# Embedding gather, pairwise and cubic field interactions, and a three-layer top network

A Trainium2 kernel in raw Bass, and a series of changes to it. Each change is traced through the code, then its result is given.

The pool engine gathers embedding rows for sixteen 32-sample units into four slots of `rows`, and the tensor engine transposes each half unit into PSUM bank 0 or 6. The scalar and vector engines turn that into fields (`xx`) and pair products (`prod`), and `t_group` multiplies the two into banks 2 to 5, from where `copy_t` moves the results to `t_sb`. In parallel the weights are multiplied, folded on the vector engine and transposed into `coef`, which `contract` applies to each block of units in bank 1. `copy_acc`, `sum_z` and `copy_z` reduce a block, and `l1`, `l2` and `l3` run the top network on chunks of 128 samples. Every order between engines is a counted semaphore, so most waits name a position in another engine's fixed program.

## The inputs

The reference program's inputs, by name, type and shape:

~~~text
dense_ctx: float32 [512, 16]
ids: int32 [512, 32]
tbl_0: float32 [125000, 64]
tbl_1: float32 [125000, 64]
tbl_2: float32 [125000, 64]
tbl_3: float32 [1250, 64]
tbl_4: float32 [1000, 64]
tbl_5: float32 [12500, 64]
tbl_6: float32 [12500, 64]
tbl_7: float32 [12500, 64]
tbl_8: float32 [1250, 64]
tbl_9: float32 [1250, 64]
tbl_10: float32 [1000, 64]
tbl_11: float32 [1250, 64]
tbl_12: float32 [1250, 64]
tbl_13: float32 [1000, 64]
tbl_14: float32 [1250, 64]
tbl_15: float32 [1250, 64]
tbl_16: float32 [1000, 64]
tbl_17: float32 [1250, 64]
tbl_18: float32 [1250, 64]
tbl_19: float32 [1000, 64]
tbl_20: float32 [1250, 64]
tbl_21: float32 [1250, 64]
tbl_22: float32 [1250, 64]
tbl_23: float32 [1250, 64]
tbl_24: float32 [1250, 64]
tbl_25: float32 [12500, 64]
tbl_26: float32 [1250, 64]
tbl_27: float32 [12500, 64]
tbl_28: float32 [12500, 64]
tbl_29: float32 [1250, 64]
tbl_30: float32 [12500, 64]
tbl_31: float32 [1250, 64]
W_top1: float32 [272, 512]
b_top1: float32 [512]
W_top2: float32 [512, 256]
b_top2: float32 [256]
W_top3: float32 [256, 1]
L0_rec_W0: float32 [128, 1024]
L0_rec_b0: float32 [128]
L0_rec_W1: float32 [128, 4096]
L0_rec_b1: float32 [128]
~~~

## The kernel

This version passes the check below.

~~~python
import concourse.bass as bass
from concourse import mybir
from contextlib import ExitStack
import numpy as np
B = 512
M = 32
D = 64
O = 128
HALF = M // 2
SHIFTS = 4
LAST = 4
QUART = HALF // 2
GRAM = QUART
OUTER, INNER, SQUARE, NEXT = 0, 16, 24, 32
NEAR = QUART * (QUART + 1) // 2
FAR = HALF
PAIRS = NEAR + 2 * FAR
COLS = PAIRS + GRAM + 1
VCOLS = NEAR + 1 + FAR
WIDE_Z = HALF + QUART
NEAR_X, FAR_X = QUART * WIDE_Z, QUART * HALF
UNIT = 32
SUB = UNIT // 2
GROUP = 8
UNITS = 4
CHUNK = UNIT * UNITS
CHUNKS = B // CHUNK
ALL = CHUNKS * UNITS
PER_GATHER = 128 // M
TILES = UNIT // PER_GATHER
NARROW = 1
BLOCKS = [(u, 2) for u in range(0, ALL - 2, 2)] + [(ALL - 2, 1), (ALL - 1, 1)]
TOP1, TOP2 = 512, 256
DENSE = 16
BANK = 512
W1_PARTS = (0, 2, 8, 16, 24, 32)
def build(nc, table, ids, base, w1t, w0p, w0x, w0g, cin_b, top1, top1d, top2, top3, b_top, dense, out):
    F32, I32 = mybir.dt.float32, mybir.dt.int32
    ALU, ACT = mybir.AluOpType, mybir.ActivationFunctionType
    with ExitStack() as ctx:
        def sb(name, cols, dt=F32):
            return ctx.enter_context(nc.sbuf_tensor(name, [128, cols], dt))
        def sem(name):
            return ctx.enter_context(nc.semaphore(name))
        def at(t, col, dims, part=0, parts=128):
            row = t[:, :].ap[0][0]
            return bass.AP(t[:, :].tensor, part * row + col, [[row, parts]] + dims)
        t_sb = sb("t_sb", 2 * COLS * CHUNK)
        coef = sb("coef", M * (NEAR_X + FAR_X))
        coef_t_at = COLS * CHUNK
        rows = sb("rows", UNITS * TILES * D)
        prod = [sb(f"prod{n}", SUB // 2 * 4 * COLS) for n in range(4)]
        xx = [sb(f"xx{n}", SUB * M) for n in range(2)]
        w1_sb = sb("w1_sb", M * O)
        w0g_sb = sb("w0g_sb", GRAM * O)
        ident = sb("ident", 128)
        stack = [sb(f"stack{n}", UNIT * n) for n in (1, 2)]
        acc_sb = [sb(f"acc_sb{n}", 2 * O) for n in range(2)]
        hid1 = [sb(f"hid1_{n}", TOP1) for n in range(2)]
        hid2 = [sb(f"hid2_{n}", TOP2) for n in range(2)]
        y_sb = sb("y_sb", B)
        cin_bias = sb("cin_bias", 4)
        top_bias = sb("top_bias", 6)
        top3_sb = sb("top3_sb", 2)
        idx = sb("idx", ALL * TILES, I32)
        cross = coef
        far_at = M * NEAR_X
        near_in, far_in = 0, 2 * 4 * (NEAR + 1)
        cross_in = far_in + 2 * 2 * 4 * FAR
        base_in = cross_in + 2 * 4 * QUART * WIDE_Z
        ids_in = base_in + idx.shape[1]
        w0p_at = coef_t_at + 128 * VCOLS
        w0x_at = w0p_at + 2 * 4 * VCOLS
        top1_at, top1d_at = 0, 2 * TOP1
        top2_at = top1d_at + TOP1
        dense_at = top2_at + 4 * TOP2
        z_at = dense_at + B
        psum = ctx.enter_context(nc.psum_tensor("psum", [128, 8 * BANK], F32))
        def bank(n, col=0, cols=BANK, part=0, parts=128):
            return psum[part:part + parts, n * BANK + col:n * BANK + col + cols]
        XT = (0, 6)
        ACC = 1
        TG = 2
        TOP = 7
        Z_BANK = [TOP] * 6 + [XT[0]] * 3
        C_BANKS = (TOP, ACC, TG, TG + 1)
        W_BANKS = (TG, TG + 1, TG + 2, TG + 3, ACC, TOP)
        ids_in_sb = sem("ids_in_sb")
        w0p_in_sb, w0x_in_sb = sem("w0p_in_sb"), sem("w0x_in_sb")
        w1_in_sb = [sem(f"w1_in_sb{n}") for n in range(len(W1_PARTS) - 1)]
        small_in_sb = sem("small_in_sb")
        top_in_sb = sem("top_in_sb")
        w0g_in_sb = sem("w0g_in_sb")
        idx_ready = sem("idx_ready")
        ident_zero, ident_ready = sem("ident_zero"), sem("ident_ready")
        gathered = [[sem(f"gathered{s}_{g}") for g in range(2)] for s in range(UNITS)]
        xt_done = sem("xt_done")
        xx_ready = sem("xx_ready")
        gram_ready = sem("gram_ready")
        prod_ready = sem("prod_ready")
        fills_ready = sem("fills_ready")
        w0_ready = sem("w0_ready")
        bias_ready = sem("bias_ready")
        t_done = sem("t_done")
        t_copied = [sem(f"t_copied{p}") for p in range(2)]
        packed = [sem(f"packed{b}") for b in range(len(BLOCKS))]
        block_done = sem("block_done")
        acc_copied = sem("acc_copied")
        z_done, z_copied = sem("z_done"), sem("z_copied")
        stack_ready = sem("stack_ready")
        u_done = sem("u_done")
        u_copied = sem("u_copied")
        fold_step = sem("fold_step")
        coef_tr = sem("coef_tr")
        coef_ready = [sem(f"coef_ready{n}") for n in range(2)]
        l1_done, l1_ready = sem("l1_done"), sem("l1_ready")
        l2_done, l2_ready = sem("l2_done"), sem("l2_ready")
        l3_done, l3_ready = sem("l3_done"), sem("l3_ready")
        stored = sem("stored")
        SLOTS = [(n, 2) for n in range(0, M, 2)]
        STEPS_W = (("near", 0), ("near", 1), ("far", 0), ("far", 1), ("near", 2), ("near", 3))
        for kind, n in STEPS_W:
            SLOTS += [(QUART * n + x, 2) for x in range(0, QUART, 2)] if kind == "near" else [(HALF * n + x, 4) for x in range(0, HALF, 4)]
        FIRST = M // 2
        V_GROUPS = -(-VCOLS // 4)
        COPIER = [int(n >= 5 and n % 3 == 2) for n in range(V_GROUPS)]
        FOLD_ALL = 12
        TOP_DMAS = 6
        def wait(eng, s, n):
            if n > 0:
                eng.wait_ge(s, n)
        block = ctx.enter_context(nc.Block())
        def t_at(u):
            return u // UNITS % 2 * COLS * CHUNK + u % UNITS * UNIT
        def copier(group, p):
            return int(p == 1 and (group % 2 == 1 if 8 <= group < 4 * (ALL - 1) else group < 8 or group % 4 > 1))
        def copied(n, groups):
            return sum(copier(i, p) == n if i // 4 >= NARROW else p == n == 0 for i in range(groups) for p in range(2))
        def transpose_rows(pe, u, g):
            pe.wait_ge(gathered[u % UNITS][g], 16 * TILES // 2 * (u // UNITS + 1))
            for ready in (xx_ready, prod_ready):
                wait(pe, ready, 2 * (u - 1) + g + 1)
            for t in range(TILES // 4):
                c = (u % UNITS * TILES + TILES // 2 * g + 2 * t) * D
                last = pe.matmul(bank(XT[g], 128 * t, 128), rows[:, c:c + 2 * D], ident[:, :],
                                 is_transpose=True, start=True, stop=True)
            last.then_inc(xt_done, 1)
        def narrow_group(pe, u, v):
            g = v // 2
            p, x0 = prod[2 * (u % 2) + g], g * SUB // 2 * M
            for n in range(GROUP // 2):
                j = GROUP // 2 * (v % 2) + n
                x = x0 + j * M
                for k in range(2):
                    for e in range(2):
                        y = (4 * j + 2 * k + e) * COLS
                        for r in range(2):
                            last = pe.matmul(bank(TG + 2 * (v % 2) + r, n * COLS, COLS, 32 * (2 * e + k), M),
                                             xx[u % 2][D * r:D * (r + 1), x:x + M],
                                             p[D * r:D * (r + 1), y:y + COLS], start=True, stop=True)
            return last
        def wide_group(pe, u, v):
            g = v // 2
            p, x0 = prod[2 * (u % 2) + g], g * SUB // 2 * M
            for n in range(2):
                for i in range(2):
                    j = 4 * (v % 2) + 2 * i + n
                    x, y = x0 + j * M, 4 * j * COLS
                    for k in range(2):
                        for r in range(2):
                            last = pe.matmul(bank(TG + 2 * (v % 2) + r, 2 * n * COLS, 2 * COLS, 32 * (2 * i + k), M),
                                             xx[u % 2][D * r:D * (r + 1), x:x + M],
                                             p[D * r:D * (r + 1), y + 2 * k * COLS:y + 2 * (k + 1) * COLS],
                                             start=True, stop=True)
            return last
        def t_group(pe, u, v):
            if v % 2 == 0:
                pe.wait_ge(gram_ready, 2 * u + v // 2 + 1)
                pe.wait_ge(prod_ready, 2 * u + v // 2 + 1)
            for n in range(2):
                wait(pe, t_copied[n], copied(n, 4 * u + v - 1))
            last = (narrow_group if u < NARROW else wide_group)(pe, u, v)
            last.then_inc(t_done, 1)
        def t_half(pe, u, g):
            t_group(pe, u, 2 * g)
            t_group(pe, u, 2 * g + 1)
        def copy_t(eng, copy, n, u, v):
            if u == UNITS and v < 2:
                eng.wait_ge(coef_tr, V_GROUPS)
            if u >= 2 * UNITS:
                eng.wait_ge(block_done, (u - 2 * UNITS) // 2 + 1)
            eng.wait_ge(t_done, 4 * u + v + 1)
            if u < NARROW:
                src = at(psum, (TG + 2 * (v % 2)) * BANK, [[1, COLS], [BANK, 2], [COLS, GROUP // 2]])
                dst = at(t_sb, t_at(u) + v * GROUP // 2, [[CHUNK, COLS], [SUB, 2], [1, GROUP // 2]])
                copy(dst, src).then_inc(t_copied[n], 1)
            for p in range(2 if u >= NARROW else 0):
                if copier(4 * u + v, p) != n:
                    continue
                for e in range(2):
                    src = at(psum, (TG + 2 * (v % 2)) * BANK + e * COLS, [[1, COLS], [BANK, 2], [2 * COLS, 2]], D * p, D)
                    dst = at(t_sb, t_at(u) + v * GROUP + 4 * p, [[CHUNK, COLS], [2, 2], [1, 2]], D * e, D)
                    last = copy(dst, src)
                last.then_inc(t_copied[n], 1)
        def act_copy_t(act, u, v):
            copy_t(act, lambda o, i: act.activation(o, i, ACT.Copy), 0, u, v)
        def dve_copy_t(dve, u, v):
            copy_t(dve, dve.tensor_copy, 1, u, v)
        def act_xx(act, u, g):
            act.wait_ge(xt_done, 2 * u + g + 1)
            wait(act, t_done, 4 * (u - 2) + 2 * (g + 1))
            x0 = g * SUB // 2 * M
            act.activation(xx[u % 2][:, x0:x0 + SUB // 2 * M], bank(XT[g], 0, SUB // 2 * M), ACT.Copy).then_inc(xx_ready, 1)
        def act_gram(act, u, g):
            act.wait_ge(xx_ready, 2 * u + g + 1)
            wait(act, t_done, 4 * (u - 2) + 2 * (g + 1))
            src = at(xx[u % 2], g * SUB // 2 * M, [[GRAM, 2 * SUB], [1, GRAM]])
            dst = at(prod[2 * (u % 2) + g], PAIRS, [[COLS, 2 * SUB], [1, GRAM]])
            act.activation(dst, src, ACT.Copy).then_inc(gram_ready, 1)
        def products(dve, u, g):
            p, x, x0 = prod[2 * (u % 2) + g], xx[u % 2], g * SUB // 2 * M
            dve.wait_ge(xt_done, 2 * u + g + 1)
            dve.wait_ge(xx_ready, 2 * u + g + 1)
            wait(dve, t_done, 4 * (u - 2) + 2 * (g + 1))
            def pairs(col, out, first, a, second, b):
                return dve.tensor_tensor(at(p, col, out), at(psum, XT[g] * BANK + a, first), at(x, x0 + b, second), ALU.mult)
            pairs(OUTER, [[COLS, 2 * SUB], [4, 4], [1, 4]], [[QUART, 2 * SUB], [1, 4], [0, 4]], 0,
                  [[QUART, 2 * SUB], [0, 4], [1, 4]], 4)
            pairs(INNER, [[COLS, 2 * SUB], [4, 2], [2, 2], [1, 2]], [[QUART, 2 * SUB], [4, 2], [1, 2], [0, 2]], 0,
                  [[QUART, 2 * SUB], [4, 2], [0, 2], [1, 2]], 2)
            pairs(SQUARE, [[COLS, 2 * SUB], [1, QUART]], [[QUART, 2 * SUB], [1, QUART]], 0,
                  [[QUART, 2 * SUB], [1, QUART]], 0)
            pairs(NEXT, [[COLS, 2 * SUB], [1, 4]], [[QUART, 2 * SUB], [2, 4]], 0, [[QUART, 2 * SUB], [2, 4]], 1)
            pairs(NEAR, [[COLS, 2 * SUB], [1, 2 * FAR]], [[HALF, SUB], [1, QUART], [0, QUART]], 0,
                  [[HALF, SUB], [0, QUART], [1, QUART]], QUART).then_inc(prod_ready, 1)
        Z_HALF, Z_QUART = (QUART, 0, 0, 0), (0, HALF, HALF, HALF)
        def w_bank(n):
            return W_BANKS[n % len(W_BANKS)]
        def w_bank_free(pe, n):
            wait(pe, u_copied, n - len(W_BANKS) + 1)
        def pair_products(pe, n):
            x0, count = SLOTS[n]
            w_bank_free(pe, n)
            if n == 0:
                pe.wait_ge(w0_ready, 1)
            for x in range(x0, x0 + count):
                if x in W1_PARTS:
                    pe.wait_ge(w1_in_sb[W1_PARTS.index(x)], 16)
                last = pe.matmul(bank(w_bank(n), (x - x0) * 4 * VCOLS, 4 * VCOLS), w1_sb[:, x * O:(x + 1) * O],
                                 at(t_sb, w0p_at + x // HALF * 4 * VCOLS, [[1, 4 * VCOLS]]), start=True, stop=True)
            last.then_inc(u_done, 1)
        def near_products(pe, n):
            x0, count = SLOTS[n]
            w_bank_free(pe, n)
            if n == FIRST:
                pe.wait_ge(w0_ready, 2)
            for x in range(x0, x0 + count):
                last = pe.matmul(bank(w_bank(n), (x - x0) * NEAR_X, NEAR_X), w1_sb[:, x * O:(x + 1) * O],
                                 at(t_sb, w0x_at + x // QUART * NEAR_X, [[1, NEAR_X]]), start=True, stop=True)
            last.then_inc(u_done, 1)
        def far_products(pe, n):
            x0, count = SLOTS[n]
            w_bank_free(pe, n)
            q = x0 // QUART ^ 1
            for x in range(x0, x0 + count):
                last = pe.matmul(bank(w_bank(n), (x - x0) * FAR_X, FAR_X), w1_sb[:, x * O:(x + 1) * O],
                                 at(t_sb, w0x_at + q * NEAR_X + Z_HALF[q], [[WIDE_Z, QUART], [1, HALF]]), start=True, stop=True)
            last.then_inc(u_done, 1)
        def copy_pairs(act, n):
            act.wait_ge(u_done, n + 1)
            src = at(psum, w_bank(n) * BANK, [[4 * VCOLS, 2], [VCOLS, 4], [1, VCOLS]])
            dst = at(t_sb, coef_t_at + SLOTS[n][0], [[1, 2], [M, 4], [128, VCOLS]])
            act.activation(dst, src, ACT.Copy).then_inc(u_copied, 1)
        def copy_cross(act, n):
            x0, count = SLOTS[n]
            c, size = (x0 * NEAR_X, 2 * NEAR_X) if count == 2 else (far_at + x0 * FAR_X, 4 * FAR_X)
            act.wait_ge(u_done, n + 1)
            act.activation(cross[:, c:c + size], bank(w_bank(n), 0, size), ACT.Copy).then_inc(u_copied, 1)
        def add_cross(dve, col, block, field, dims, src, src_dims):
            dst = coef_t_at + col * 128 + M * block + field
            return dve.tensor_tensor(at(t_sb, dst, dims), at(t_sb, dst, dims), at(cross, src, src_dims), ALU.add)
        def near_parts(q):
            k, e = divmod(q, 2)
            if q in (0, 3):
                return [(0, QUART if q == 0 else 0, WIDE_Z)]
            return [(Z_HALF[q], HALF * (1 - k), HALF), (Z_QUART[q], HALF * k + QUART * (1 - e), QUART)]
        def fold_near(dve, q, second):
            YS, XS, block, x = WIDE_Z, NEAR_X, 2 * (q % 2) + q // 2, q * QUART
            for z, f, n in near_parts(q):
                def add(col, dims, x_n, y_n, strides):
                    return add_cross(dve, col, block, f, [[128 * d, c] for d, c in dims] + [[1, n]],
                                     (x + x_n) * XS + y_n * YS + z, [[d, c] for d, (_, c) in zip(strides, dims)] + [[1, n]])
                add(OUTER, [(4, 4), (1, 4)], *((4, 0, (YS, XS)) if second else (0, 4, (XS, YS))))
                for m in (0, 4):
                    add(INNER + m, [(2, 2), (1, 2)], *((m + 2, m, (YS, XS)) if second else (m, m + 2, (XS, YS))))
                last = add(NEXT, [(1, 4)], *((1, 0) if second else (0, 1)), (2 * XS + 2 * YS,))
                if not second:
                    last = add(SQUARE, [(1, QUART)], 0, 0, (XS + YS,))
            last.then_inc(fold_step, 1)
        def fold_far(dve, k, second):
            def add(col, blocks, dims, x, a, src_dims):
                block = [[M * (blocks[1] - blocks[0]), len(blocks)]]
                return add_cross(dve, NEAR + 1 + col, blocks[0], HALF * (1 - k), block + dims + [[1, HALF]],
                                 far_at + (HALF * k + x) * FAR_X + a * HALF, src_dims + [[1, HALF]])
            for half in range(1 if k == 0 else 2):
                blocks, step = ((0, 1, 2, 3), 2) if k == 0 else ((1 - half, 3 - half), 4)
                if second:
                    for n in range(2):
                        last = add(n * QUART, blocks, [[128, QUART]], QUART, 2 * half + n, [[step * HALF, len(blocks)], [FAR_X, QUART]])
                else:
                    last = add(0, blocks, [[128, FAR]], 2 * half, 0, [[step * FAR_X, len(blocks)], [HALF, FAR]])
            last.then_inc(fold_step, 1)
        def copied_w(dve, step):
            dve.wait_ge(u_copied, FIRST + 4 * (step + 1))
        def transpose_coef(pe, n):
            if n == 0:
                pe.wait_ge(fold_step, FOLD_ALL)
            if n >= 4:
                pe.wait_ge(coef_ready[COPIER[n - 4]], COPIER[:n - 3].count(COPIER[n - 4]))
            for i in range(4 * n, min(4 * n + 4, VCOLS)):
                c = coef_t_at + i * 128
                last = pe.matmul(bank(C_BANKS[n % 4], (i - 4 * n) * 128, 128), t_sb[:, c:c + 128],
                                 ident[:, :], is_transpose=True, start=True, stop=True)
            last.then_inc(coef_tr, 1)
        def copy_coef(eng, copy, n):
            c = min(4, VCOLS - 4 * n) * O
            eng.wait_ge(coef_tr, n + 1)
            copy(coef[:, 4 * n * O:4 * n * O + c], bank(C_BANKS[n % 4], 0, c)).then_inc(coef_ready[COPIER[n]], 1)
        PARTS = (0, 13, 25, NEAR + 1, VCOLS)
        T_COL = [*range(NEAR), COLS - 1, *range(NEAR, NEAR + FAR)]
        def pack(sp, b):
            u, units = BLOCKS[b]
            for n in range(2):
                wait(sp, t_copied[n], copied(n, 4 * (u + units)))
            for e in range(2):
                for k in range(2):
                    dims = [[CHUNK, FAR], [1, units * UNIT]]
                    c, p = t_at(u) + NEAR * CHUNK, 2 * M * e + HALF * (1 - k)
                    sp.dma_start(at(t_sb, c, dims, p + M * (1 - k), HALF),
                                 at(t_sb, c + FAR * CHUNK, dims, p + M * k, HALF)).then_inc(packed[b], 16)
        def contract(pe, b, part):
            u, units = BLOCKS[b]
            if part == 0:
                for n in range(2):
                    wait(pe, t_copied[n], copied(n, 4 * (u + units)))
                wait(pe, acc_copied, b)
                for i in range(GRAM):
                    contract_tile(pe, b, i, GRAM, 0, PAIRS + i, w0g_sb[:, i * O:(i + 1) * O])
            if part == 3:
                pe.wait_ge(packed[b], 4 * 16)
            for i in range(PARTS[part], PARTS[part + 1]):
                last = contract_tile(pe, b, i, VCOLS, 1, T_COL[i], coef[:, i * O:(i + 1) * O])
            if part == 3:
                last.then_inc(block_done, 1)
        def contract_tile(pe, b, i, n, half, col, w):
            u, units = BLOCKS[b]
            width = units * UNIT
            places = 128 // width
            c, j = t_at(u) + col * CHUNK, i % places * width
            return pe.matmul(bank(ACC, half * O, O, j, width), t_sb[:, c:c + width], w,
                             start=i < places, stop=i >= n - places, tile_position=(0, j))
        def copy_acc(eng, copy, b):
            eng.wait_ge(block_done, b + 1)
            wait(eng, z_done, b - 1)
            copy(acc_sb[b % 2][:, :], bank(ACC, 0, 2 * O)).then_inc(acc_copied, 1)
        def z_out(b, n):
            width = BLOCKS[b][1] * UNIT
            return bank(Z_BANK[b], 2 * O + n * width, width)
        def sum_z(pe, b):
            if b == 0:
                pe.wait_ge(stack_ready, 2)
            pe.wait_ge(acc_copied, b + 1)
            if Z_BANK[b] == TOP:
                wait(pe, l3_ready, b // 2)
            wait(pe, z_copied, b)
            for n in range(2):
                last = pe.matmul(z_out(b, n), acc_sb[b % 2][:, n * O:(n + 1) * O], stack[BLOCKS[b][1] - 1][:, :],
                                 start=True, stop=True)
            last.then_inc(z_done, 1)
        def copy_z(act, b):
            act.wait_ge(z_done, b + 1)
            u, units = BLOCKS[b]
            for n in range(2):
                last = act.activation(at(w1_sb, z_at + n * B + u * UNIT, [[1, units * UNIT]]), z_out(b, n),
                                      ACT.Identity, bias=cin_bias[:, 2 + n:3 + n])
            last.then_inc(z_copied, 1)
        END = CHUNKS - 1
        L1_LAST = [bank(TG + j, 0, CHUNK) for j in range(TOP1 // 128)]
        L2_LAST = [bank(XT[0], 0, CHUNK), bank(ACC, 0, CHUNK)]
        L3_LAST = bank(TG, 0, CHUNK, 0, 1)
        Z_BLOCKS = [sum(u < UNITS * (c + 1) for u, units in BLOCKS) for c in range(CHUNKS)]
        def l1_out(c, j):
            return L1_LAST[j] if c == END else bank(TOP, j * CHUNK, CHUNK)
        def l2_out(c, j):
            return L2_LAST[j] if c == END else bank(TOP, j * CHUNK, CHUNK)
        def l3_out(c):
            return L3_LAST if c == END else bank(TOP, 2 * CHUNK, CHUNK, 0, 1)
        def l1(pe, c):
            if c == 0:
                pe.wait_ge(top_in_sb, TOP_DMAS * 16)
            def dense_part(j):
                pe.matmul(l1_out(c, j), w1_sb[:, top1d_at + 128 * j:top1d_at + 128 * (j + 1)],
                          w1_sb[:, dense_at + c * CHUNK:dense_at + (c + 1) * CHUNK], start=True, stop=False)
            for j in range(TOP1 // 128 if c == END else 0):
                dense_part(j)
            pe.wait_ge(z_copied, Z_BLOCKS[c])
            for j in range(TOP1 // 128):
                if c < END:
                    dense_part(j)
                for n in range(2):
                    w, z = top1_at + n * TOP1 + 128 * j, z_at + n * B + c * CHUNK
                    last = pe.matmul(l1_out(c, j), w1_sb[:, w:w + 128], w1_sb[:, z:z + CHUNK], start=False, stop=(n == 1))
                if c == END or j == TOP1 // 128 - 1:
                    last.then_inc(l1_done, 1)
        def l1_relu(act, c):
            for j in range(TOP1 // 128):
                act.wait_ge(l1_done, c + 1 + (j if c == END else 0))
                act.activation(hid1[c % 2][:, j * CHUNK:(j + 1) * CHUNK], l1_out(c, j), ACT.Relu,
                               bias=top_bias[:, j:j + 1]).then_inc(l1_ready, 1)
        def l2(pe, c):
            for j in range(TOP2 // 128):
                for n in range(TOP1 // 128):
                    if j == 0 and (c == END or n == 0):
                        pe.wait_ge(l1_ready, TOP1 // 128 * c + (n + 1 if c == END else TOP1 // 128))
                    w = top2_at + n * TOP2 + 128 * j
                    last = pe.matmul(l2_out(c, j), w1_sb[:, w:w + 128], hid1[c % 2][:, n * CHUNK:(n + 1) * CHUNK],
                                     start=(n == 0), stop=(n == 3))
                if c == END or j == TOP2 // 128 - 1:
                    last.then_inc(l2_done, 1)
        def l2_relu(act, c):
            for j in range(TOP2 // 128):
                act.wait_ge(l2_done, c + 1 + (j if c == END else 0))
                act.activation(hid2[c % 2][:, j * CHUNK:(j + 1) * CHUNK], l2_out(c, j), ACT.Relu,
                               bias=top_bias[:, 4 + j:5 + j]).then_inc(l2_ready, 1)
        def l3(pe, c):
            for n in range(TOP2 // 128):
                if c == END or n == 0:
                    pe.wait_ge(l2_ready, TOP2 // 128 * c + (n + 1 if c == END else TOP2 // 128))
                last = pe.matmul(l3_out(c), top3_sb[:, n:n + 1], hid2[c % 2][:, n * CHUNK:(n + 1) * CHUNK],
                                 start=(n == 0), stop=(n == 1))
            last.then_inc(l3_done, 1)
        def copy_y(act, c):
            act.wait_ge(l3_done, c + 1)
            act.activation(y_sb[0:1, c * CHUNK:(c + 1) * CHUNK], l3_out(c), ACT.Copy).then_inc(l3_ready, 1)
        EVEN = 12
        def top_step(u, n):
            c = (u - n) // UNITS
            return c if 0 <= c < END - 1 and u == UNITS * c + n else None
        @block.sync
        def _(sp):
            sp.dma_start(at(t_sb, ids_in, [[1, idx.shape[1]]]).bitcast(I32), ids).then_inc(ids_in_sb, 16)
            sp.dma_start(at(t_sb, near_in, [[1, cross_in - near_in]]), w0p).then_inc(w0p_in_sb, 16)
            for n, (x0, x1) in enumerate(zip(W1_PARTS, W1_PARTS[1:])):
                sp.dma_start(w1_sb[:, x0 * O:x1 * O], w1t[:, x0 * O:x1 * O]).then_inc(w1_in_sb[n], 16)
            sp.dma_start(at(t_sb, cross_in, [[1, base_in - cross_in]]), w0x).then_inc(w0x_in_sb, 16)
            sp.dma_start(cin_bias[:, 0:2], cin_b).then_inc(small_in_sb, 16)
            sp.dma_start(top_bias[:, :], b_top).then_inc(small_in_sb, 16)
            sp.dma_start(w0g_sb[:, :], w0g).then_inc(w0g_in_sb, 16)
            sp.wait_ge(u_done, len(SLOTS))
            sp.dma_start(top3_sb[:, :], top3).then_inc(top_in_sb, 16)
            pack(sp, 0)
            sp.wait_ge(t_done, 4 * 3)
            sp.dma_start(w1_sb[:, top1_at:top1_at + TOP1], top1[:, 0:TOP1]).then_inc(top_in_sb, 16)
            sp.wait_ge(t_done, 4 * 4)
            sp.dma_start(w1_sb[:, top1_at + TOP1:top1_at + 2 * TOP1], top1[:, TOP1:2 * TOP1]).then_inc(top_in_sb, 16)
            pack(sp, 1)
            sp.wait_ge(t_done, 4 * 5)
            sp.dma_start(w1_sb[:, top2_at:top2_at + 4 * TOP2], top2).then_inc(top_in_sb, 16)
            sp.wait_ge(t_done, 4 * 6)
            sp.dma_start(w1_sb[:, top1d_at:top1d_at + TOP1], top1d).then_inc(top_in_sb, 16)
            sp.dma_start(w1_sb[:, dense_at:dense_at + B], dense).then_inc(top_in_sb, 16)
            for b in range(2, len(BLOCKS)):
                pack(sp, b)
            sp.wait_ge(l3_ready, CHUNKS)
            sp.dma_start(out, y_sb[0:1, :]).then_inc(stored, 16)
            sp.wait_ge(stored, 16)
        @block.gpsimd
        def _(pool):
            pool.memset(ident[:, :], 0.0).then_inc(ident_zero, 1)
            pool.wait_ge(ident_zero, 1)
            pool.affine_select(out=ident[:, :], in_=ident[:, :], compare_op=ALU.not_equal, fill=1.0, base=0,
                               pattern=[[-1, 128]], channel_multiplier=1).then_inc(ident_ready, 1)
            pool.wait_ge(idx_ready, 1)
            for u in range(ALL):
                s = u % UNITS
                for n in range(TILES):
                    if u >= UNITS and n % (TILES // 2) == 0:
                        pool.wait_ge(xt_done, 2 * (u - UNITS) + n // (TILES // 2) + 1)
                    c = (s * TILES + n) * D
                    g = u * TILES + n
                    pool.indirect_dma_start(rows[:, c:c + D], None, table[:, :],
                                            bass.IndirectOffsetOnAxis(ap=idx[:, g:g + 1], axis=0))\
                        .then_inc(gathered[s][n // (TILES // 2)], 16)
        @block.tensor
        def _(pe):
            pe.wait_ge(ident_ready, 1)
            for n in range(10):
                pe.matmul(bank(TG, 0, 128), ident[:, :], ident[:, :], start=True, stop=True)
            for n in range(FIRST):
                if n == 9:
                    transpose_rows(pe, 0, 0)
                pair_products(pe, n)
            transpose_rows(pe, 0, 1)
            for step, (kind, _) in enumerate(STEPS_W):
                for n in range(FIRST + 4 * step, FIRST + 4 * (step + 1)):
                    (near_products if kind == "near" else far_products)(pe, n)
                    if n in (FIRST + 6, FIRST + 10):
                        transpose_rows(pe, 1, (FIRST + 6, FIRST + 10).index(n))
                    if n == FIRST + 21:
                        transpose_rows(pe, 2, 0)
            pe.wait_ge(u_copied, len(SLOTS))
            pe.wait_ge(fills_ready, 1)
            for v in range(4):
                t_group(pe, 0, v)
            for n in range(V_GROUPS):
                if n == C_BANKS.index(TG):
                    pe.wait_ge(t_copied[0], copied(0, 3))
                transpose_coef(pe, n)
                if n == 10:
                    transpose_rows(pe, 2, 1)
            for n in range(2):
                wait(pe, coef_ready[n], COPIER.count(n))
            pe.wait_ge(w0g_in_sb, 16)
            t_half(pe, 1, 0)
            t_half(pe, 1, 1)
            for u in range(2, EVEN):
                b = u // 2 - 1
                for g in range(2):
                    if b == 0:
                        contract(pe, b, 2 * (u % 2) + g)
                    if u < EVEN - 1:
                        transpose_rows(pe, u + 1, g)
                    t_half(pe, u, g)
                    if u == EVEN - 1:
                        transpose_rows(pe, u + 1, g)
                    if b > 0:
                        contract(pe, b, 2 * (u % 2) + g)
                    if g == 0 and top_step(u, 7) is not None:
                        l1(pe, top_step(u, 7))
                    if g == 1 and top_step(u, 7) is not None:
                        l2(pe, top_step(u, 7))
                    if g == 0 and top_step(u, 8) is not None:
                        l3(pe, top_step(u, 8))
                if u % 2 == 0 and b >= 1:
                    sum_z(pe, b - 1)
            t_half(pe, 12, 0)
            l3(pe, 1)
            contract(pe, 5, 0)
            transpose_rows(pe, 13, 0)
            sum_z(pe, 4)
            t_half(pe, 12, 1)
            contract(pe, 5, 1)
            contract(pe, 5, 2)
            transpose_rows(pe, 13, 1)
            t_half(pe, 13, 0)
            contract(pe, 5, 3)
            transpose_rows(pe, 14, 0)
            sum_z(pe, 5)
            t_half(pe, 13, 1)
            l1(pe, 2)
            transpose_rows(pe, 14, 1)
            t_half(pe, 14, 0)
            contract(pe, 6, 0)
            contract(pe, 6, 1)
            transpose_rows(pe, 15, 0)
            t_half(pe, 14, 1)
            contract(pe, 6, 2)
            transpose_rows(pe, 15, 1)
            contract(pe, 6, 3)
            t_half(pe, 15, 0)
            for part in range(4):
                contract(pe, 7, part)
            t_half(pe, 15, 1)
            sum_z(pe, 6)
            l2(pe, 2)
            contract(pe, 8, 0)
            contract(pe, 8, 1)
            sum_z(pe, 7)
            contract(pe, 8, 2)
            l3(pe, 2)
            contract(pe, 8, 3)
            sum_z(pe, 8)
            l1(pe, 3)
            l2(pe, 3)
            l3(pe, 3)
        @block.scalar
        def _(act):
            def plain(o, i):
                return act.activation(o, i, ACT.Copy)
            act.dma_start(at(t_sb, base_in, [[1, idx.shape[1]]]).bitcast(I32), base).then_inc(ids_in_sb, 16)
            for n in range(FIRST):
                if n == 9:
                    act_xx(act, 0, 0)
                    act_gram(act, 0, 0)
                copy_pairs(act, n)
            act_xx(act, 0, 1)
            act_gram(act, 0, 1)
            for n in range(FIRST, len(SLOTS)):
                if n in (FIRST + 7, FIRST + 11):
                    act_xx(act, 1, (FIRST + 7, FIRST + 11).index(n))
                    act_gram(act, 1, (FIRST + 7, FIRST + 11).index(n))
                copy_cross(act, n)
            for g in range(2):
                act_copy_t(act, 0, 2 * g)
                act_copy_t(act, 0, 2 * g + 1)
            for n in range(V_GROUPS):
                if COPIER[n] == 0:
                    copy_coef(act, plain, n)
                if n == 10:
                    act_xx(act, 2, 0)
                    act_gram(act, 2, 0)
            act.wait_ge(bias_ready, 1)
            def copies(u, g):
                act_copy_t(act, u, 2 * g)
                act_copy_t(act, u, 2 * g + 1)
            def fields_in(u, g):
                act_xx(act, u, g)
                act_gram(act, u, g)
            act_xx(act, 2, 1)
            copies(1, 0)
            act_gram(act, 2, 1)
            copies(1, 1)
            for u in range(2, EVEN):
                if u % 2 == 0 and u >= 4:
                    copy_acc(act, plain, u // 2 - 2)
                for g in range(2):
                    if u < EVEN - 1:
                        fields_in(u + 1, g)
                        copies(u, g)
                    else:
                        copies(u, g)
                        fields_in(u + 1, g)
                    if g == 0 and top_step(u, 7) is not None:
                        l1_relu(act, top_step(u, 7))
                    if g == 1 and top_step(u, 7) is not None:
                        l2_relu(act, top_step(u, 7))
                    if g == 0 and top_step(u, 8) is not None:
                        copy_y(act, top_step(u, 8))
                if u % 2 == 0 and u >= 4:
                    copy_z(act, u // 2 - 2)
            copy_acc(act, plain, 4)
            copies(12, 0)
            copy_y(act, 1)
            fields_in(13, 0)
            copy_z(act, 4)
            copies(12, 1)
            fields_in(13, 1)
            copies(13, 0)
            copy_acc(act, plain, 5)
            fields_in(14, 0)
            copy_z(act, 5)
            copies(13, 1)
            fields_in(14, 1)
            l1_relu(act, 2)
            copies(14, 0)
            fields_in(15, 0)
            copies(14, 1)
            fields_in(15, 1)
            copy_acc(act, plain, 6)
            copies(15, 0)
            copies(15, 1)
            copy_z(act, 6)
            l2_relu(act, 2)
            copy_z(act, 7)
            copy_y(act, 2)
            copy_z(act, 8)
            l1_relu(act, 3)
            l2_relu(act, 3)
            copy_y(act, 3)
        @block.vector
        def _(dve):
            dve.wait_ge(ids_in_sb, 32)
            n = idx.shape[1]
            dve.tensor_tensor(idx[:, :], at(t_sb, ids_in, [[1, n]]).bitcast(I32),
                              at(t_sb, base_in, [[1, n]]).bitcast(I32), ALU.add).then_inc(idx_ready, 1)
            dve.wait_ge(w0p_in_sb, 16)
            for n, c, w, by in ((NEAR + 1, 0, near_in, 0), (FAR, NEAR + 1, far_in, 4 * FAR)):
                size = 4 * n * (2 if by else 1)
                last = dve.tensor_tensor(at(t_sb, w0p_at + c, [[4 * VCOLS, 2], [VCOLS, 4], [1, n]]),
                                         at(t_sb, w, [[by, 2], [n, 4], [1, n]]),
                                         at(t_sb, w + size, [[by, 2], [n, 4], [1, n]]), ALU.add)
            last.then_inc(w0_ready, 1)
            for n in range(8):
                last = dve.memset(at(prod[n // 2], COLS * (1 + SUB * (n % 2)) - 1, [[COLS, SUB]]), 1.0)
            last.then_inc(fills_ready, 1)
            dve.wait_ge(fills_ready, 1)
            products(dve, 0, 0)
            dve.wait_ge(w0x_in_sb, 16)
            n = 4 * QUART * WIDE_Z
            dve.tensor_tensor(at(t_sb, w0x_at, [[1, n]]), at(t_sb, cross_in, [[1, n]]),
                              at(t_sb, cross_in + n, [[1, n]]), ALU.add).then_inc(w0_ready, 1)
            products(dve, 0, 1)
            dve.wait_ge(ident_ready, 1)
            dve.tensor_tensor(stack[1][:, :], ident[:, 0:2 * UNIT], ident[:, 2 * UNIT:4 * UNIT], ALU.add)\
                .then_inc(stack_ready, 1)
            dve.wait_ge(stack_ready, 1)
            dve.tensor_tensor(stack[0][:, :], stack[1][:, 0:UNIT], stack[1][:, UNIT:2 * UNIT], ALU.add)\
                .then_inc(stack_ready, 1)
            dve.wait_ge(small_in_sb, 32)
            dve.tensor_scalar(cin_bias[:, 2:4], cin_bias[:, 0:2], float(D), None, ALU.mult).then_inc(bias_ready, 1)
            copied_w(dve, 0)
            fold_near(dve, 0, False)
            dve.wait_ge(fold_step, 1)
            fold_near(dve, 0, True)
            copied_w(dve, 1)
            fold_near(dve, 1, False)
            dve.wait_ge(fold_step, 3)
            fold_near(dve, 1, True)
            products(dve, 1, 0)
            copied_w(dve, 2)
            fold_far(dve, 0, False)
            dve.wait_ge(fold_step, 5)
            fold_far(dve, 0, True)
            copied_w(dve, 3)
            fold_far(dve, 1, False)
            dve.wait_ge(fold_step, 7)
            fold_far(dve, 1, True)
            copied_w(dve, 4)
            fold_near(dve, 2, False)
            dve.wait_ge(fold_step, 9)
            fold_near(dve, 2, True)
            copied_w(dve, 5)
            fold_near(dve, 3, False)
            dve.wait_ge(fold_step, 11)
            fold_near(dve, 3, True)
            products(dve, 1, 1)
            for n in range(V_GROUPS):
                if COPIER[n] == 1:
                    copy_coef(dve, dve.tensor_copy, n)
            for v in range(4):
                dve_copy_t(dve, 1, v)
            products(dve, 2, 0)
            products(dve, 2, 1)
            for u in range(2, ALL - 1):
                for g in range(2):
                    dve_copy_t(dve, u, 2 * g + 1)
                    products(dve, u + 1, g)
            copy_acc(dve, dve.tensor_copy, 7)
            dve_copy_t(dve, ALL - 1, 2)
            dve_copy_t(dve, ALL - 1, 3)
            copy_acc(dve, dve.tensor_copy, 8)
def _near():
    out = np.zeros((2, 2, NEAR, 2), np.int64)
    for e in range(2):
        for k in range(2):
            at = [(a, 4 + b) for a in range(4) for b in range(4)]
            at += [(4 * n + a, 4 * n + 2 + b) for n in range(2) for a in range(2) for b in range(2)]
            at += [(h, h) for h in range(QUART)] + [(2 * h, 2 * h + 1) for h in range(4)]
            out[e, k] = np.array(at) + HALF * k + QUART * e
    return out.reshape(4, NEAR, 2)
def _far():
    out = np.zeros((2, 2, 2, FAR, 2), np.int64)
    for x_half in range(2):
        k = 1 - x_half
        for e in range(2):
            for half in range(2):
                a = QUART // 2 * e + 2 * half
                out[x_half, e, k ^ half] = [(HALF * k + a + m // QUART, HALF * k + QUART + m % QUART) for m in range(FAR)]
    return out.reshape(2, 4, FAR, 2)
def _cross():
    out = np.zeros((4, QUART, WIDE_Z, 2), np.int64)
    for q in range(4):
        other = [HALF * (1 - q // 2) + n for n in range(HALF)]
        near = [(q ^ 1) * QUART + n for n in range(QUART)]
        for y in range(QUART):
            out[q, y] = [(q * QUART + y, z) for z in (near + other if q == 0 else other + near)]
    return out
def kernel(**inputs):
    import concourse.bacc as bacc
    from concourse import mybir as _mybir
    from concourse.bass_utils import run_bass_kernel_spmd
    a = {name: np.asarray(x) for name, x in inputs.items()}
    tables = [a[f"tbl_{f}"] for f in range(M)]
    starts = np.cumsum([0] + [t.shape[0] for t in tables])[:-1].astype(np.int32)
    ids = np.concatenate([
        a["ids"][:NARROW * UNIT].reshape(NARROW, 2, TILES // 2, PER_GATHER, M).transpose(3, 4, 0, 2, 1).reshape(128, -1),
        a["ids"][NARROW * UNIT:].reshape(-1, TILES // 2, 2, 2, 2, M).transpose(2, 4, 5, 0, 1, 3).reshape(128, -1)], axis=1)
    base = np.ascontiguousarray(np.broadcast_to(np.tile(starts, PER_GATHER)[:, None], ids.shape))
    w0 = a["L0_rec_W0"].reshape(O, M, M)
    w1 = a["L0_rec_W1"].reshape(O, M, O)
    def both(at):
        return np.stack([w0[:, at[..., 0], at[..., 1]], w0[:, at[..., 1], at[..., 0]]], axis=1)
    near = _near()
    w0n = np.zeros((O, 2, 4, NEAR + 1), w0.dtype)
    w0n[..., :NEAR] = both(near)
    w0n[:, 1, :, :NEAR][:, near[..., 0] == near[..., 1]] = 0
    w0n[:, 0, 0, NEAR] = a["L0_rec_b0"]
    w0p = np.concatenate([w0n.reshape(O, -1), both(_far()).reshape(O, -1)], axis=1)
    w0x = both(_cross())
    w0g = w0.reshape(O, M, 2, 2, GRAM).transpose(3, 2, 1, 4, 0).reshape(128, GRAM * O)
    arrays = {
        "table": np.concatenate(tables, axis=0),
        "ids": ids,
        "base": base,
        "w1t": w1.transpose(2, 1, 0).reshape(O, M * O),
        "w0p": w0p,
        "w0x": w0x.reshape(O, -1),
        "w0g": w0g,
        "cin_b": np.stack([a["L0_rec_b0"], a["L0_rec_b1"]], axis=1),
        "top1": a["W_top1"][:2 * O].reshape(2, O, TOP1).transpose(1, 0, 2).reshape(O, -1),
        "top1d": np.pad(a["W_top1"][2 * O:], ((0, 128 - DENSE), (0, 0))),
        "top2": a["W_top2"].reshape(4, 128, TOP2).transpose(1, 0, 2).reshape(128, -1),
        "top3": a["W_top3"].reshape(2, 128).T,
        "b_top": np.concatenate([a["b_top1"].reshape(4, 128), a["b_top2"].reshape(2, 128)], axis=0).T,
        "dense": np.pad(a["dense_ctx"].T, ((0, 128 - DENSE), (0, 0))),
    }
    arrays = {name: np.ascontiguousarray(x) for name, x in arrays.items()}
    nc = bacc.Bacc("TRN2", target_bir_lowering=False, num_devices=1)
    args = [nc.dram_tensor(name, x.shape, _mybir.dt.from_np(x.dtype), kind="ExternalInput").ap()
            for name, x in arrays.items()]
    out = nc.dram_tensor("out", (4, B // 4), _mybir.dt.float32, kind="ExternalOutput").ap()
    build(nc, *args, out)
    r = run_bass_kernel_spmd(nc, [arrays], core_ids=[0])
    return r.results[0]["out"].reshape(B, 1)
~~~

## The check

Each version is built for the chip and then run in the instruction-level simulator with its race detector on. The run must end, and the outputs must be finite and agree with the reference within bounds. A version can fail by a data race (a PSUM bank conflict among them), a semaphore race, a deadlock, NaN or inf, wrong values, a read of memory that it has not written, or a refusal by the build. The simulator fills memory that was never written with NaN and refuses most reads of bytes that still belong to an earlier tile.

## Change 1, to the kernel above

~~~diff
--- before.py
+++ after.py
@@ -510,14 +510,14 @@
                         transpose_rows(pe, 2, 0)
             pe.wait_ge(u_copied, len(SLOTS))
             pe.wait_ge(fills_ready, 1)
-            for v in range(4):
-                t_group(pe, 0, v)
+            for u in range(NARROW):
+                t_half(pe, u, 0)
+                t_half(pe, u, 1)
+            transpose_rows(pe, 2, 1)
             for n in range(V_GROUPS):
                 if n == C_BANKS.index(TG):
-                    pe.wait_ge(t_copied[0], copied(0, 3))
+                    pe.wait_ge(t_copied[0], copied(0, 4 * NARROW - 1))
                 transpose_coef(pe, n)
-                if n == 10:
-                    transpose_rows(pe, 2, 1)
             for n in range(2):
                 wait(pe, coef_ready[n], COPIER.count(n))
             pe.wait_ge(w0g_in_sb, 16)
~~~

The change issues unit 0's groups through `t_half` in a loop over `NARROW` and moves `transpose_rows(pe, 2, 1)` from inside the `transpose_coef` loop to before it. Two things are to be checked: whether the `t_copied[0]` wait still covers the last readers of banks `TG` and `TG + 1`, and whether the `xx_ready` and `prod_ready` counts for `transpose_rows(pe, 2, 1)` arrive without needing any later `coef_tr`.

`narrow_group` writes `bank(TG + 2 * (v % 2) + r, ...)`, so groups 0 and 2 of unit 0 use banks 2 and 3, and groups 1 and 3 use banks 4 and 5. The two `t_half` calls issue groups 0 to 3 in that order, and `act_copy_t` adds one to `t_copied[0]` per group. With `NARROW` at 1, `copied(0, 4 * NARROW - 1)` is 3. The third increment is the copy of group 2, the last reader of banks 2 and 3, and the wait stands before `transpose_coef(pe, 2)`. This place holds.

`transpose_rows(pe, 2, 1)` waits for 4 in `xx_ready` and in `prod_ready`. The fourth `xx_ready` is `act_xx(act, 1, 1)`, at slot `FIRST + 11`, ahead of the scalar engine's `copy_coef` loop. The fourth `prod_ready` is `products(dve, 1, 1)`, after the last fold and ahead of the vector engine's `copy_coef` loop. The folds wait for `u_copied`, and the tensor engine has already passed its wait for all 40 slots. Unit 2's gathers carry no `xt_done` wait. Every count arrives before `coef_tr` is needed.

Verdict: it passes the check.

Result: the version passed the check.

## Change 2, to the kernel above

~~~diff
--- before.py
+++ after.py
@@ -442,7 +442,7 @@
         def copy_y(act, c):
             act.wait_ge(l3_done, c + 1)
             act.activation(y_sb[0:1, c * CHUNK:(c + 1) * CHUNK], l3_out(c), ACT.Copy).then_inc(l3_ready, 1)
-        EVEN = 12
+        EVEN, LATE = 12, 9
         def top_step(u, n):
             c = (u - n) // UNITS
             return c if 0 <= c < END - 1 and u == UNITS * c + n else None
@@ -525,23 +525,25 @@
             t_half(pe, 1, 1)
             for u in range(2, EVEN):
                 b = u // 2 - 1
+                if b == 1:
+                    sum_z(pe, 0)
                 for g in range(2):
                     if b == 0:
                         contract(pe, b, 2 * (u % 2) + g)
-                    if u < EVEN - 1:
+                    if u < LATE:
                         transpose_rows(pe, u + 1, g)
                     t_half(pe, u, g)
-                    if u == EVEN - 1:
-                        transpose_rows(pe, u + 1, g)
                     if b > 0:
                         contract(pe, b, 2 * (u % 2) + g)
                     if g == 0 and top_step(u, 7) is not None:
                         l1(pe, top_step(u, 7))
+                    if u >= LATE:
+                        transpose_rows(pe, u + 1, g)
                     if g == 1 and top_step(u, 7) is not None:
                         l2(pe, top_step(u, 7))
                     if g == 0 and top_step(u, 8) is not None:
                         l3(pe, top_step(u, 8))
-                if u % 2 == 0 and b >= 1:
+                if u % 2 == 0 and b >= 2:
                     sum_z(pe, b - 1)
             t_half(pe, 12, 0)
             l3(pe, 1)
@@ -621,17 +623,18 @@
             act_gram(act, 2, 1)
             copies(1, 1)
             for u in range(2, EVEN):
-                if u % 2 == 0 and u >= 4:
+                if u % 2 == 0 and u >= 6:
                     copy_acc(act, plain, u // 2 - 2)
                 for g in range(2):
-                    if u < EVEN - 1:
+                    if u < LATE:
                         fields_in(u + 1, g)
-                        copies(u, g)
-                    else:
-                        copies(u, g)
-                        fields_in(u + 1, g)
+                    if (u, g) == (3, 1):
+                        copy_acc(act, plain, 0)
+                    copies(u, g)
                     if g == 0 and top_step(u, 7) is not None:
                         l1_relu(act, top_step(u, 7))
+                    if u >= LATE:
+                        fields_in(u + 1, g)
                     if g == 1 and top_step(u, 7) is not None:
                         l2_relu(act, top_step(u, 7))
                     if g == 0 and top_step(u, 8) is not None:
~~~

The change moves block 0's `copy_acc` and `sum_z` earlier and, from unit `LATE` on, places `transpose_rows` and `fields_in` for the next unit after the current unit's work. Two things are to be checked: whether `z_done` rises once per block, so that `copy_z`'s wait for `b + 1` names its own sums, and whether the scalar engine takes `fields_in` and `l1_relu` in an order the tensor engine can serve.

`b = u // 2 - 1` is 1 at `u` = 4 and at `u` = 5, so `if b == 1:` issues `sum_z(pe, 0)` twice, and block 0 alone raises `z_done` to 2. `copy_z(act, 0)` closes unit 4 on the scalar engine: it waits for `z_done` 1, which the first call gives, and reads `z_out(0, n)` in bank 7.

The second call writes the same columns. Its waits are `stack_ready` 2 and `acc_copied` 1, both met already; the `l3_ready` and `z_copied` waits are empty for `b` = 0. The tensor engine's previous wait on the scalar engine's copies, in `t_group(pe, 4, 3)`, reaches group 17; groups 18 and 19 and then `copy_z(act, 0)` lie beyond it. Write and read of bank 7 are unordered, which the Trainium skill's PSUM page calls a collision. `copy_z(act, 1)` would also pass its wait for 2 early, but it comes with unit 6, later.

From `LATE` on, `l1` precedes `transpose_rows` and `l1_relu` precedes `fields_in`, so that order agrees.

Verdict: it fails with a data race.

Result: the version failed with a data race.

~~~text
PsumBankConflict: PSUM bank conflict (core 0): PE WRITE(psum) and the earlier Activation READ(psum) both use PSUM bank 7, partitions 0-31, and nothing orders them: the earlier instruction is Activation instruction #127 and engine PE is only synchronized with Activation instructions through #117. Two engines may not access one 2048-byte PSUM bank within the same 32-partition quadrant at the same time, reads included and whether or not their bytes overlap (here partitions 0-127 on Activation and 0-127 on PE): the bank is one single-ported RAM per partition and the hardware does not arbitrate. On trn2 the NEFF runs to completion and NRT reports TRAINIUM_NC_ERROR_TYPE_PSUM_COLLISION (NRT_EXEC_COMPLETED_WITH_ERR, code 1004), a colliding read can return corrupted data and a colliding Activation or DVE write is mostly dropped; measured for every pairing of a PE write, an Activation read or write and a DVE read or write in one block, clean across quadrants and across banks. Order the two with a semaphore wait, or put them on different banks. (neuron-cc's scheduler fences such pairs, in a pass concourse does not run; Tile serializes the accesses to each PSUM bank.)
[cut]
~~~

## Change 3, to the kernel above

~~~diff
--- before.py
+++ after.py
@@ -123,13 +123,16 @@
             SLOTS += [(QUART * n + x, 2) for x in range(0, QUART, 2)] if kind == "near" else [(HALF * n + x, 4) for x in range(0, HALF, 4)]
         FIRST = M // 2
         V_GROUPS = -(-VCOLS // 4)
-        COPIER = [int(n >= 5 and n % 3 == 2) for n in range(V_GROUPS)]
+        COPIER = [int(n in (7, 10, 12)) for n in range(V_GROUPS)]
         FOLD_ALL = 12
         TOP_DMAS = 6
         def wait(eng, s, n):
             if n > 0:
                 eng.wait_ge(s, n)
         block = ctx.enter_context(nc.Block())
+        AHEAD = 9
+        def opened(h):
+            return [divmod(k, 2) for k in (h + 2, h + 3) if k - h == (3 if k <= AHEAD else 2)]
         def t_at(u):
             return u // UNITS % 2 * COLS * CHUNK + u % UNITS * UNIT
         def copier(group, p):
@@ -442,7 +445,7 @@
         def copy_y(act, c):
             act.wait_ge(l3_done, c + 1)
             act.activation(y_sb[0:1, c * CHUNK:(c + 1) * CHUNK], l3_out(c), ACT.Copy).then_inc(l3_ready, 1)
-        EVEN = 12
+        EVEN, LATE = 12, 9
         def top_step(u, n):
             c = (u - n) // UNITS
             return c if 0 <= c < END - 1 and u == UNITS * c + n else None
@@ -516,13 +519,15 @@
                 if n == C_BANKS.index(TG):
                     pe.wait_ge(t_copied[0], copied(0, 3))
                 transpose_coef(pe, n)
-                if n == 10:
+                if n == 6:
                     transpose_rows(pe, 2, 1)
             for n in range(2):
                 wait(pe, coef_ready[n], COPIER.count(n))
             pe.wait_ge(w0g_in_sb, 16)
             t_half(pe, 1, 0)
             t_half(pe, 1, 1)
+            for x in opened(3):
+                transpose_rows(pe, *x)
             for u in range(2, EVEN):
                 b = u // 2 - 1
                 for g in range(2):
@@ -537,6 +542,8 @@
                         contract(pe, b, 2 * (u % 2) + g)
                     if g == 0 and top_step(u, 7) is not None:
                         l1(pe, top_step(u, 7))
+                    if u >= LATE:
+                        transpose_rows(pe, u + 1, g)
                     if g == 1 and top_step(u, 7) is not None:
                         l2(pe, top_step(u, 7))
                     if g == 0 and top_step(u, 8) is not None:
@@ -600,38 +607,39 @@
                     act_xx(act, 1, (FIRST + 7, FIRST + 11).index(n))
                     act_gram(act, 1, (FIRST + 7, FIRST + 11).index(n))
                 copy_cross(act, n)
-            for g in range(2):
-                act_copy_t(act, 0, 2 * g)
-                act_copy_t(act, 0, 2 * g + 1)
-            for n in range(V_GROUPS):
-                if COPIER[n] == 0:
-                    copy_coef(act, plain, n)
-                if n == 10:
-                    act_xx(act, 2, 0)
-                    act_gram(act, 2, 0)
-            act.wait_ge(bias_ready, 1)
             def copies(u, g):
                 act_copy_t(act, u, 2 * g)
                 act_copy_t(act, u, 2 * g + 1)
             def fields_in(u, g):
                 act_xx(act, u, g)
                 act_gram(act, u, g)
-            act_xx(act, 2, 1)
+            for v in range(4):
+                act_copy_t(act, 0, v)
+                if v == 3 - 1:
+                    fields_in(2, 0)
+            for n in range(V_GROUPS):
+                if COPIER[n] == 0:
+                    copy_coef(act, plain, n)
+                if n == 6:
+                    act_xx(act, 2, 1)
+            act_gram(act, 2, 1)
+            act.wait_ge(bias_ready, 1)
             copies(1, 0)
-            act_gram(act, 2, 1)
             copies(1, 1)
+            for x in opened(3):
+                fields_in(*x)
             for u in range(2, EVEN):
                 if u % 2 == 0 and u >= 4:
                     copy_acc(act, plain, u // 2 - 2)
                 for g in range(2):
-                    if u < EVEN - 1:
-                        fields_in(u + 1, g)
-                        copies(u, g)
-                    else:
-                        copies(u, g)
-                        fields_in(u + 1, g)
+                    if u < LATE:
+                        for x in opened(2 * u + g):
+                            fields_in(*x)
+                    copies(u, g)
                     if g == 0 and top_step(u, 7) is not None:
                         l1_relu(act, top_step(u, 7))
+                    if u >= LATE:
+                        fields_in(u + 1, g)
                     if g == 1 and top_step(u, 7) is not None:
                         l2_relu(act, top_step(u, 7))
                     if g == 0 and top_step(u, 8) is not None:
@@ -724,17 +732,20 @@
             dve.wait_ge(fold_step, 11)
             fold_near(dve, 3, True)
             products(dve, 1, 1)
-            for n in range(V_GROUPS):
-                if COPIER[n] == 1:
-                    copy_coef(dve, dve.tensor_copy, n)
+            products(dve, 2, 0)
+            copy_coef(dve, dve.tensor_copy, 7)
+            copy_coef(dve, dve.tensor_copy, 10)
+            copy_coef(dve, dve.tensor_copy, 12)
             for v in range(4):
                 dve_copy_t(dve, 1, v)
-            products(dve, 2, 0)
             products(dve, 2, 1)
+            for x in opened(3):
+                products(dve, *x)
             for u in range(2, ALL - 1):
                 for g in range(2):
                     dve_copy_t(dve, u, 2 * g + 1)
-                    products(dve, u + 1, g)
+                    for x in opened(2 * u + g):
+                        products(dve, *x)
             copy_acc(dve, dve.tensor_copy, 7)
             dve_copy_t(dve, ALL - 1, 2)
             dve_copy_t(dve, ALL - 1, 3)
~~~

The change reassigns and reorders the `coef` copies and uses `opened` to run field preparation further ahead, adding `transpose_rows` calls before the unit loop and from `LATE` on. Two things are to be checked: whether every `coef_ready` wait in `transpose_coef` covers the previous reader of its bank, and whether the tensor engine transposes each `(u, g)` once, in the order `act_xx` and `products` count on `xt_done`.

`transpose_coef(pe, n)` reuses the bank of group `n - 4` and waits for `COPIER[:n - 3].count(COPIER[n - 4])`, that group's rank among its engine's copies. The vector engine copies 7, 10 and 12 in order, and the scalar engine copies the other eleven in ascending order. Group 11 waits for one `coef_ready[1]`, the copy of group 7. This place holds.

`opened(3)` tests k = 5, with difference 2, and k = 6, with difference 3, and returns `[(3, 0)]`. The tensor engine transposes (3, 0) before the unit loop, and at `u` = 2, `g` = 0 the kept line `if u < EVEN - 1:` transposes it again. The first call raises `xt_done` to 7. Unit 7's first gather waits for 2 * 3 + 0 + 1 = 7, so it refills the first half of slot 3 in `rows`. The second call reads that half behind `gathered[3][0]` 64, `xx_ready` 5 and `prod_ready` 5, all met before the refill began.

The same matmul also overwrites bank 0 under `act_xx(act, 3, 0)`, but it takes in its operand before it writes. The repeats from `LATE` come later.

Verdict: it fails with a data race.

Result: the version failed with a data race.

~~~text
RaceCondition: Single-core race (core 0)
READ(rows) without proper synchronization with prior op WRITE(rows) that updates gathered3_0 to 80, but this READ only waited on gathered3_0 >= 64. The prior op is SDMA packets on SWDGE queue 0 (qPoolDynamic) engines 0,1,2,3,4,5,6,7,8,9,10,11,12,13,14,15 (#56 on engine 0).
Prior Instruction I-316 :  PL DMACopy out=[dt.float32@rows_set+1536:[[2048, 128], [1, 64]]] in=[dt.float32@table_set:[[64, 488750], [1, 64]], dt.int32@idx_set+56:[[128, 128], [1, 1]], R[Pool_last_index_314]] queue=qPoolDynamic mode=Copy oob_is_err=True cce_op=AluOpType.bypass single_packet=False ant_dge_precooked=False  update:S[gathered3_0]+=16
[cut]
~~~

## Change 4, to the kernel above

~~~diff
--- before.py
+++ after.py
@@ -442,7 +442,7 @@
         def copy_y(act, c):
             act.wait_ge(l3_done, c + 1)
             act.activation(y_sb[0:1, c * CHUNK:(c + 1) * CHUNK], l3_out(c), ACT.Copy).then_inc(l3_ready, 1)
-        EVEN = 12
+        EVEN, LATE = 12, 9
         def top_step(u, n):
             c = (u - n) // UNITS
             return c if 0 <= c < END - 1 and u == UNITS * c + n else None
@@ -525,23 +525,25 @@
             t_half(pe, 1, 1)
             for u in range(2, EVEN):
                 b = u // 2 - 1
+                if u == 4:
+                    sum_z(pe, 0)
                 for g in range(2):
                     if b == 0:
                         contract(pe, b, 2 * (u % 2) + g)
-                    if u < EVEN - 1:
+                    if u < LATE:
                         transpose_rows(pe, u + 1, g)
                     t_half(pe, u, g)
-                    if u == EVEN - 1:
-                        transpose_rows(pe, u + 1, g)
                     if b > 0:
                         contract(pe, b, 2 * (u % 2) + g)
                     if g == 0 and top_step(u, 7) is not None:
                         l1(pe, top_step(u, 7))
+                    if u >= LATE:
+                        transpose_rows(pe, u + 1, g)
                     if g == 1 and top_step(u, 7) is not None:
                         l2(pe, top_step(u, 7))
                     if g == 0 and top_step(u, 8) is not None:
                         l3(pe, top_step(u, 8))
-                if u % 2 == 0 and b >= 1:
+                if u % 2 == 0 and b >= 2:
                     sum_z(pe, b - 1)
             t_half(pe, 12, 0)
             l3(pe, 1)
@@ -624,14 +626,15 @@
                 if u % 2 == 0 and u >= 4:
                     copy_acc(act, plain, u // 2 - 2)
                 for g in range(2):
-                    if u < EVEN - 1:
+                    if u < LATE:
                         fields_in(u + 1, g)
-                        copies(u, g)
-                    else:
-                        copies(u, g)
-                        fields_in(u + 1, g)
+                    if (u, g) == (3, 1):
+                        copy_acc(act, plain, 0)
+                    copies(u, g)
                     if g == 0 and top_step(u, 7) is not None:
                         l1_relu(act, top_step(u, 7))
+                    if u >= LATE:
+                        fields_in(u + 1, g)
                     if g == 1 and top_step(u, 7) is not None:
                         l2_relu(act, top_step(u, 7))
                     if g == 0 and top_step(u, 8) is not None:
~~~

The change places `sum_z(pe, 0)` at the start of unit 4, a `copy_acc` of block 0 at `(3, 1)`, and the next unit's transposes later from `LATE` on. Two things are to be checked: whether `acc_copied` rises once per block, so that `contract` and `sum_z` wait for the right copy of bank `ACC`, and whether `fields_in` from `LATE` on follows the tensor engine's order.

`copy_acc(act, plain, 0)` is issued at `(u, g) == (3, 1)`. The kept line `if u % 2 == 0 and u >= 4:` issues `copy_acc(act, plain, u // 2 - 2)` at `u` = 4, which is block 0 again. Both write `acc_sb[0]` from bank `ACC`. The second waits for `block_done` 1, met before the first began, and `wait(eng, z_done, b - 1)` is empty. Between them `copies(3, 1)` waits for `t_done` 15 and 16, raised by `t_half(pe, 3, 1)`, whose own waits are on fields and earlier copies. So nothing waited for tells that the first write has landed. Program order on the scalar or vector engine does not stand in for that, as the vector engine's waits on its own `fold_step` show, so the two writes are unordered.

In unit 4 `sum_z(pe, 0)` and `contract(pe, 1, 0)` ask for `acc_copied` 1, so neither is held behind the second copy. The count is off further on too: block 0 alone brings `acc_copied` to 2, so `contract(pe, 2, 0)` may overwrite bank `ACC` before block 1 is copied. That belongs to unit 6, so the double write in unit 4 is met first.

From `LATE` on, `transpose_rows(pe, u + 1, g)` stands between `l1` and `l2`, and `fields_in(u + 1, g)` between `l1_relu` and `l2_relu`; these agree.

Verdict: it fails with a data race.

Result: the version failed with a data race.

~~~text
RaceCondition: Single-core race (core 0)
WRITE(acc_sb0) without proper synchronization with prior op WRITE(acc_sb0) which is Activation instruction #103, but this WRITE is only synchronized with Activation instructions through #101.
Prior Instruction I-3127 : ACT Activation wait:S[block_done]>=1 out=[dt.float32@acc_sb0_set:[[256, 128], [1, 256]]] in=[dt.float32@psum_set+512:[[4096, 128], [1, 256]], 0, 1, 0] func=ActivationFunctionType.Copy  update:S[acc_copied]++1
Current Instruction I-3137 : ACT Activation wait:S[block_done]>=1 out=[dt.float32@acc_sb0_set:[[256, 128], [1, 256]]] in=[dt.float32@psum_set+512:[[4096, 128], [1, 256]], 0, 1, 0] func=ActivationFunctionType.Copy  update:S[acc_copied]++1
~~~
